# A change to a kernel

A Trainium2 kernel in raw Bass. Each change is traced through the code before it is run; then its result is given, and at the end why.

## The inputs

The reference program's inputs, by name, type and shape:

~~~text
dense_ctx: float32 [512, 16]
ids: int32 [512, 32]
tbl_0: float32 [125000, 32]
tbl_1: float32 [1250, 32]
tbl_2: float32 [12500, 32]
tbl_3: float32 [12500, 32]
tbl_4: float32 [12500, 32]
tbl_5: float32 [12500, 32]
tbl_6: float32 [1250, 32]
tbl_7: float32 [1250, 32]
tbl_8: float32 [125000, 32]
tbl_9: float32 [1000, 32]
tbl_10: float32 [1250, 32]
tbl_11: float32 [1250, 32]
tbl_12: float32 [1000, 32]
tbl_13: float32 [125000, 32]
tbl_14: float32 [125000, 32]
tbl_15: float32 [125000, 32]
tbl_16: float32 [1250, 32]
tbl_17: float32 [1250, 32]
tbl_18: float32 [125000, 32]
tbl_19: float32 [125000, 32]
tbl_20: float32 [1250, 32]
tbl_21: float32 [12500, 32]
tbl_22: float32 [1000, 32]
tbl_23: float32 [12500, 32]
tbl_24: float32 [12500, 32]
tbl_25: float32 [1250, 32]
tbl_26: float32 [1000, 32]
tbl_27: float32 [1000, 32]
tbl_28: float32 [1000, 32]
tbl_29: float32 [1250, 32]
tbl_30: float32 [1000, 32]
tbl_31: float32 [1000, 32]
W_top1: float32 [272, 512]
b_top1: float32 [512]
W_top2: float32 [512, 256]
b_top2: float32 [256]
W_top3: float32 [256, 1]
L0_rec_filter_0: float32 [1, 1024, 128]
L0_rec_filter_1: float32 [1, 4096, 128]
~~~

## The kernel

This version passes the check below. Parts that the changes do not touch are left out, as marked.

~~~python
from contextlib import ExitStack
import concourse.bass as bass
from concourse import mybir
FP32 = mybir.dt.float32
FP32R = mybir.dt.float32r
INT32 = mybir.dt.int32
ALU = mybir.AluOpType
ACT = mybir.ActivationFunctionType
B, F, D = 512, 32, 32
N1 = N2 = 128
DENSE, H1, H2 = 16, 512, 256
P = 128
BLOCKS = B // P
DC = 4
COLS = DC * P
CPB = D // DC
CHUNKS = BLOCKS * CPB
HG = COLS // N2
GROUPS = F // HG
EACH = GROUPS // 2
SHIFTS = F // 2
COPIES = P // F
UNROLL = 2
CPAIRS = DC // 2
TREE = 3
STEPS = 5
SPLIT = (1, 2, 3, 4)
DVE_PAIR = {0: (1,), 4: (2,), 8: (3,), 12: (4, 0)}
PAIR_ORDER = [step for steps in DVE_PAIR.values() for step in steps]
ACT_PAIR_HIGH = {4: 1, 8: 2, 13: 3, 16: 4}
ACT_HIGH16, DVE_LOW16 = 17, 20
PE_PRODUCT = {17: 1, 19: 2, 21: 3, 22: 0, 24: 4}
PRODUCT_ORDER = list(PE_PRODUCT.values())
FIRST_PAIRS = [1, 0, 2, 3, 4]
FIRST_ORDER = [1, 2, 3, 4, 0]
ACT_HIGH, DVE_LOW, DVE_SUM = 25, 28, 0
ACT_X0 = 21
ACT_X4 = 29
ACT_TURN, DVE_TURN = 0, 8
QUAD = 32
ACT_LEFT, DVE_FOLD = 21, 24
DVE_Z1_HALF, DVE_Z1, DVE_Z2, PE_Z2, ACT_Z2 = 8, 12, 16, 22, 25
LAST_TABLES = 6
WARM_UP = 16
def dlrm_tower(nc, ids, tables, w0_ab, w0_ba, w0_half, w1, w_top1, b_top1, w_top2, b_top2, w_top3, dense_t,
               identity, parity, x0_dram, out):
    ctx = ExitStack()
    with ctx:
        def sb(name, shape, dt=FP32):
            return ctx.enter_context(nc.sbuf_tensor(name, shape, dt))
        def sem(name):
            return ctx.enter_context(nc.semaphore(name))
        ident = sb("ident", [P, P])
        ids_sb = sb("ids_sb", [P, BLOCKS, F], INT32)
        ids_next = sb("ids_next", [P, F], INT32)
        rows_next = sb("rows_next", [P, F, D])
        rows = sb("rows", [P, BLOCKS, F, D])
        x0 = [sb(f"x0_{i}", [P, F, DC]) for i in range(2)]
        turn_in = sb("turn_in", [P, DC * F])
# ... lines 60 to 79 left out
        cur_low = [sb(f"cur_low_{i}", [P, COLS], FP32R) for i in range(2)]
        sum1 = sb("sum1", [P, BLOCKS, DC, P])
        acc = sb("acc", [P, 4, 2, N2])
        parts = [[sb(f"parts_{i}{j}", [P, EACH * HG * N2]) for j in range(2)] for i in range(2)]
        half_a = sb("half", [P, 2, 512])
        mark = sb("mark", [P, 1])
        sum2 = sb("sum2", [P, BLOCKS, DC, N2])
        wt1 = sb("wt1", [P, 2, H1])
        wt1_dense = sb("wt1_dense", [P, H1], FP32R)
        wt2 = sb("wt2", [P, H1 // P, H2])
        wt3 = sb("wt3", [P, H2 // P])
        bt1 = sb("bt1", [P, H1 // P])
        bt2 = sb("bt2", [P, H2 // P])
        dense_sb = sb("dense_sb", [P, B], FP32R)
        z1 = x4[0]
        free = w1_sb[:].rearrange("p h n -> p (h n)")
        a1 = free[:, 0:H1 // P * B].rearrange("p (k b) -> p k b", b=B)
        a2 = free[:, H1 // P * B:(H1 + H2) // P * B].rearrange("p (k b) -> p k b", b=B)
        z1_half = free[:, (H1 + H2) // P * B:][:, 0:BLOCKS * 2 * P].rearrange("p (k h b) -> p k h b", k=BLOCKS, h=2)
        half = [half_a[:], free[:, DC * 2 * N2:DC * 4 * N2].rearrange("p (t n) -> p t n", t=2)]
        left = free[:, 0:DC * 2 * N2].rearrange("p (t l n) -> p t l n", t=DC, l=2)
        z2, y_sb = pair[1], pair[0][0:1, 0:B]
        z2_half = free[:, H1 // P * B:(H1 + H2) // P * B].rearrange("p (k t n) -> p k t n", k=BLOCKS, t=2)
        z2_rows = rows_next[:].rearrange("p f d -> p (f d)")[:, 0:BLOCKS * N2].rearrange("p (k n) -> p k n", n=N2)
        first_x0 = parts[0][0][:, 0:DC * (F + SHIFTS)].rearrange("p (d f) -> p d f", d=DC)
        last_totals = acc[:, 0, :, :]
        first_totals = free[:, DC * 2 * N2:DC * 2 * N2 + 2 * N2]
        spare = free[:, (H1 + H2) // P * B:]
        first_relu, two_sums, one_sum = spare[:, 0:2 * N2], spare[:, 2 * N2:4 * N2], spare[:, 4 * N2:5 * N2]
        sum_and_third = spare[:, 5 * N2:6 * N2]
        dense_raw = [parts[0][1][:, i * 512:(i + 1) * 512] for i in range(2)]
        first_wide = [parts[1][i // 4][:, i % 4 * COLS:(i % 4 + 1) * COLS] for i in range(1 + STEPS)]
        def first_fields(step):
            first_field, field_step = (0, 0) if step < 0 else (SHIFTS, 0) if step == 0 else ((step - 1) * COPIES, 1)
            src = first_x0[:, 0, first_field:]
            return bass.AP(src.tensor, src.offset,
                           [[EACH * HG * N2, P], [F + SHIFTS, DC], [1, F], [field_step, COPIES]])
        def spread_out(step):
            return first_wide[1 + step].rearrange("p (d f i) -> p d f i", d=DC, f=F)
        bank = [ctx.enter_context(nc.psum_tensor(f"bank{i}", [P, COLS], FP32)) for i in range(8)]
        dve_bank, act_bank, cur_bank, x4_bank = bank[0:4], bank[4:6], bank[6], bank[7]
        z2_bank = cur_bank
        first_bank, warm_bank = [bank[5]] + dve_bank + [bank[4]], bank[7]
        def pair16_bank(chunk):
            if isinstance(chunk, int) and chunk == 0:
                return first_bank[FIRST_PAIRS.index(0) + 1]
            return x4_bank
        a1_bank, a2_bank, y_bank = [bank[4], bank[5], bank[7], dve_bank[0]], dve_bank[1:3], dve_bank[3]
        ids_in = sem("ids_in")
        w1_in = sem("w1_in")
        w0_in = sem("w0_in")
        top_in = sem("top_in")
        dense_in = sem("dense_in")
        dense_zeroed = sem("dense_zeroed")
        dense_high = sem("dense_high")
        dense_low = sem("dense_low")
        zeroed = sem("zeroed")
        w1_high_done = sem("w1_high_done")
        w1_low_done = sem("w1_low_done")
        w0_done = sem("w0_done")
        w0_half_high = sem("w0_half_high")
        w0_high_done = sem("w0_high_done")
        first_fields_ready = sem("first_fields_ready")
        dve_wide = sem("dve_wide")
        act_wide = sem("act_wide")
        first_turned = sem("first_turned")
        x4_copied = sem("x4_copied")
        first_gathered = [sem("first_gathered"), sem("last_gathered")]
        gathered = sem("gathered")
        ids_moved = sem("ids_moved")
        rows_ready = sem("rows_ready")
        x0_ready = sem("x0_ready")
# ... lines 152 to 164 left out
        cur_low_ready = sem("cur_low_ready")
        summed = sem("summed")
        for_dve = sem("for_dve")
        for_act = sem("for_act")
        mac = sem("mac")
        act_prod = sem("act_prod")
        added = [sem("added_a"), sem("added_b")]
        tree = sem("tree")
        left_copied = sem("left_copied")
        totalled = sem("totalled")
        last_totalled = sem("last_totalled")
        first_rectified = sem("first_rectified")
        folded = sem("folded")
        last_tree = sem("last_tree")
        last_total = sem("last_total")
        z1_step = sem("z1_step")
        z2_step = sem("z2_step")
        z2_turned = sem("z2_turned")
        z2_ready = sem("z2_ready")
        top_product = sem("top_product")
        top_relu = sem("top_relu")
        y_ready = sem("y_ready")
        y_out = sem("y_out")
        block = ctx.enter_context(nc.Block())
        MACS = HG * EACH
        PAIRS = CHUNKS * CPAIRS
        WRITES, LOADS = 2 * P // QUAD, STEPS
        def wait(eng, semaphore, value):
            if not isinstance(value, int) or value > 0:
                eng.wait_ge(semaphore, value)
        def block_of(chunk):
            if isinstance(chunk, int):
                return chunk // CPB
            return (chunk >> (CPB.bit_length() - 1)).with_bounds(min_val=0, max_val=BLOCKS - 1)
        def in_block(chunk):
            if isinstance(chunk, int):
                return chunk % CPB
            return (chunk & (CPB - 1)).with_bounds(min_val=0, max_val=CPB - 1)
        def products_before(chunk, step):
            if isinstance(chunk, int) and chunk < 2:
                return (chunk - 1) * STEPS + STEPS
            return (chunk - 1) * STEPS + PRODUCT_ORDER.index(step) + 1
        def paired_at(chunk, step):
            order = FIRST_PAIRS if isinstance(chunk, int) and chunk == 0 else PAIR_ORDER
            return chunk * STEPS + order.index(step) + 1
        def body_loop(eng, body):
            body(0, True, False)
            with eng.Fori(1, CHUNKS // UNROLL - 1) as turn:
                body(turn * UNROLL, False, False)
            body(CHUNKS - UNROLL, False, True)
        @block.sync
        def _(sp):
            sp.dma_start(ids_sb[:], ids.rearrange("(k p) f -> p k f", p=P)).then_inc(ids_in, 16)
            sp.dma_start(ident[:], identity).then_inc(w0_in, 16)
            sp.dma_start(w0_sb[:], w0_ab).then_inc(w0_in, 16)
            sp.dma_start(w0_t[:], w0_ba).then_inc(w0_in, 16)
            sp.dma_start(w0_half_sb[:], w0_half).then_inc(w0_in, 16)
            sp.dma_start(parity_sb[:], parity).then_inc(w0_in, 16)
            sp.dma_start(w1_sb[:], w1.rearrange("(h m) n -> m h n", h=F)).then_inc(w1_in, 16)
            sp.dma_start(wt1[:], w_top1[0:2 * P, :].rearrange("(k p) n -> p k n", p=P)).then_inc(top_in, 16)
            sp.dma_start(wt2[:], w_top2.rearrange("(k p) n -> p k n", p=P)).then_inc(top_in, 16)
            sp.dma_start(wt3[:], w_top3).then_inc(top_in, 16)
            sp.dma_start(bt1[:], b_top1).then_inc(top_in, 16)
            sp.dma_start(bt2[:], b_top2).then_inc(top_in, 16)
            for row in range(0, P, F):
                sp.dma_start(dense_raw[0][row:row + DENSE, :], w_top1[2 * P:, :]).then_inc(dense_in, 16)
                sp.dma_start(dense_raw[1][row:row + DENSE, :], dense_t).then_inc(dense_in, 16)
            def shift_through_dram(c, u):
                sp.wait_ge(turned_ready, c)
                to = x0_dram[u]
                for first_field, fields in ((0, F), (F, SHIFTS)):
                    if first_field > 0:
                        wait(sp, paired, (c - 1) * STEPS)
                    columns = fields * DC
                    for b in range(0, P, QUAD):
                        dst = bass.AP(to.tensor, to.offset + first_field * COLS + b,
                                      [[P, QUAD], [QUAD * P, columns // QUAD], [1, QUAD]])
                        sp.dma_start(dst, turned[b:b + QUAD, 0:columns].rearrange("i (k j) -> i k j", j=QUAD)).then_inc(
                            written, 16)
                sp.wait_ge(written, c * (WRITES * 16))
                def load(dst, first_field, field_step, done):
                    src = bass.AP(to.tensor, to.offset + first_field * COLS,
                                  [[COLS, F], [field_step * COLS, COPIES], [1, COLS]])
                    sp.dma_start(dst, src).then_inc(done, 16)
                load(x4[u][:], 0, 0, x4_loaded)
                wait(sp, loaded, (c - 1) * (LOADS * 16))
                load(shifts[u][:, 0, :], SHIFTS, 0, loaded)
                for step in range(1, STEPS):
                    load(shifts[u][:, step, :], (step - 1) * COPIES, 1, loaded)
            shift_through_dram(1, 1)
            def body(first_chunk, first, last):
                for u in range(UNROLL):
                    if not last:
                        shift_through_dram(first_chunk + u + 2, u)
            body_loop(sp, body)
            sp.wait_ge(y_ready, 1)
            sp.dma_start(out.rearrange("b o -> o b"), y_sb).then_inc(y_out, 16)
            sp.wait_ge(y_out, 16)
        @block.gpsimd
        def _(pool):
            pool.wait_ge(ids_in, 16)
            for f in range(F):
                nc.gpsimd.indirect_dma_start(
                    out=rows[:, 0, f, :], out_offset=None, in_=tables[f],
                    in_offset=bass.IndirectOffsetOnAxis(ids_sb[:, 0, f:f + 1], 0)).then_inc(
                        first_gathered[f >= F - LAST_TABLES], 16)
            def add_halves(pair_no, q):
                pool.wait_ge(act_prod, (pair_no + 1) * (2 * EACH))
                pool.wait_ge(mac, (pair_no + 1) * (2 * MACS))
                nc.gpsimd.tensor_tensor(mark[:], mark[:], mark[:], ALU.subtract)
                width = EACH * HG * N2 // 2
                for ab in range(2):
                    nc.gpsimd.dma_start(parts[q][ab][:, 0:width], parts[q][ab][:, width:2 * width],
                                        accum_op=ALU.add).then_inc(added[ab], 16)
            def sum_parts(chunk, pair_no, t):
                pool.wait_ge(added[t % 2], (pair_no + 1) * 16)
                src = parts[t // 2 % 2][t % 2]
                nc.gpsimd.tensor_tensor(half[t // 2 % 2][:, t % 2, :], src[:, 0:512], src[:, 512:1024], ALU.add).then_inc(tree, 1)
            def sum_halves(chunk, pair_no, t):
                if t % DC == 0:
                    pool.wait_ge(totalled, chunk + 1)
                pool.wait_ge(tree, pair_no * TREE + 2)
                nc.gpsimd.tensor_tensor(left[:, t % DC:t % DC + 2, :, :].rearrange("p t l n -> p t (l n)"),
                                        half[t // 2 % 2][:, :, 0:256], half[t // 2 % 2][:, :, 256:512], ALU.add).then_inc(tree, 1)
            def pair_lows(c, which):
                for i in which:
                    step = SPLIT[i]
                    pool.wait_ge(pair_high_done, (c - 1) * len(SPLIT) + i + 1)
                    nc.gpsimd.tensor_tensor(pair_low[step - 1][:], pair[step - 1], pair_high[step][:].bitcast(FP32),
                                            ALU.subtract).then_inc(pair_low_done, 1)
            tiles = CPB * DC
            rows_at = tiles - 2 * DC - 7
            EARLY = F * (tiles - 1 - rows_at) // tiles
# ... lines 298 to 302 left out
            def gather(f):
                nc.gpsimd.indirect_dma_start(
                    out=rows_next[:, f, :], out_offset=None, in_=tables[f],
                    in_offset=bass.IndirectOffsetOnAxis(ids_next[:, f:f + 1], 0)).then_inc(gathered, 16)
            def fetch_ids(k):
                nc.gpsimd.tensor_copy(ids_next[:], ids_sb[:, bass.ds(k, 1), :].rearrange(
                    "p o f -> p (o f)")).then_inc(ids_moved, 1)
                pool.wait_ge(ids_moved, k)
# ... lines 311 to 344 left out
            block_body(BLOCKS - 1, False, False)
            pool.wait_ge(tree, (PAIRS - 1) * TREE)
            nc.gpsimd.tensor_tensor(first_totals.rearrange("p (t n) -> p t n", t=2), left[:, 0:2, 0, :],
                                    left[:, 0:2, 1, :], ALU.add).then_inc(last_totalled, 1)
# ... lines 349 to 351 left out
            nc.gpsimd.tensor_tensor(two_sums, last_sums[:, 0:2 * N2], last_sums[:, 2 * N2:],
                                    ALU.add).then_inc(last_tree, 1)
            pool.wait_ge(first_rectified, 1)
            pool.wait_ge(last_tree, 1)
            nc.gpsimd.tensor_tensor(two_sums, two_sums, first_relu, ALU.add).then_inc(last_tree, 1)
            pool.wait_ge(last_tree, 2)
            nc.gpsimd.tensor_tensor(one_sum, two_sums[:, 0:N2], two_sums[:, N2:], ALU.add).then_inc(last_tree, 1)
        def rows_of(c):
            return rows[:, bass.ds(block_of(c), 1), :, bass.ds(in_block(c) * DC, DC)].rearrange("p o f d -> p (o f) d")
        def act_x0_waits(act, c):
            wait(act, act_prod, (c - 1) * (2 * EACH * CPAIRS))
            wait(act, mac, (c - 1) * (2 * MACS * CPAIRS))
        def act_x0(act, c, u):
            nc.scalar.copy(x0[u][:], rows_of(c)).then_inc(x0_ready, 1)
        def act_turn_waits(act, c):
            act.wait_ge(rows_ready, block_of(c) + 1)
            wait(act, turned_ready, c - 1)
        def act_turn(act, c):
            nc.scalar.copy(turn_in[:].rearrange("p (f d) -> p f d", d=DC), rows_of(c)).then_inc(turn_ready, 1)
        def act_x4(act, c, u):
            act.wait_ge(x4_loaded, c * 16)
            act.wait_ge(paired, c * STEPS)
            wait(act, folded, c - 2)
            nc.scalar.copy(x4_bank[:], x4[u][:]).then_inc(x4_ready, 1)
        def act_left(act, c, halves_before):
            act.wait_ge(tree, (c + 1) * (CPAIRS * TREE))
            act.wait_ge(low16, halves_before)
            nc.scalar.copy(x4_bank[:].rearrange("p (t n) -> p t n", t=DC), left[:, :, 0, :]).then_inc(left_copied, 1)
        def act_pair_high(act, c, step):
            act.wait_ge(paired, paired_at(c, step))
            nc.scalar.copy(pair_high[step][:], pair[step - 1]).then_inc(pair_high_done, 1)
        def act_high16(act, c):
            act.wait_ge(paired, paired_at(c, 0))
            wait(act, multiplied, products_before(c, 0))
            nc.scalar.copy(pair16_hl[:], pair16_bank(c)[:]).then_inc(high16, 1)
        def act_high(act, c, u):
            act.wait_ge(multiplied, (c + 1) * STEPS)
            wait(act, for_dve, (c - 1) * (2 * EACH * CPAIRS))
            nc.scalar.activation(cur_high[u][:], cur_bank[:], ACT.Relu).then_inc(cur_high_ready, 1)
        def act_spread(step):
            nc.scalar.copy(spread_out(step), first_fields(step)).then_inc(act_wide, 1)
        @block.scalar
        def _(act):
            act.wait_ge(w0_in, 5 * 16)
            nc.scalar.copy(w0_half_r[:], w0_half_sb[:]).then_inc(w0_half_high, 1)
            act.wait_ge(w0_done, 1)
            nc.scalar.copy(w0_high[:], w0_sb[:, SPLIT[0] - 1:SPLIT[-1], :]).then_inc(w0_high_done, 1)
            act.wait_ge(w1_in, 16)
            nc.scalar.copy(w1_high[:], w1_sb[:].rearrange("m h n -> m (h n)")).then_inc(w1_high_done, 1)
            act.wait_ge(dense_in, 8 * 16)
            act.wait_ge(dense_zeroed, 2)
            for row in range(0, P, F):
                for raw, split in zip(dense_raw, (wt1_dense, dense_sb)):
                    nc.scalar.copy(split[row:row + DENSE, :], raw[row:row + DENSE, :]).then_inc(dense_high, 1)
            act_turn_waits(act, 1)
            act_turn(act, 1)
            act.wait_ge(first_fields_ready, 3)
            act_spread(2)
            act.wait_ge(first_turned, 1)
            nc.scalar.copy(x4[0][:], first_bank[0][:]).then_inc(x4_copied, 1)
            act_spread(3)
            act_spread(4)
# ... lines 414 to 416 left out
            act_x4(act, 1, 1)
            def body(first_chunk, first, last):
                for u in range(UNROLL):
                    c = first_chunk + u
                    for q in range(CPAIRS):
# ... lines 422 to 424 left out
                        for e in range(EACH):
                            for ab in range(2):
                                slot = q * 2 * GROUPS + 4 * e + ab
                                if slot == ACT_X0 and not (last and u == UNROLL - 1):
                                    act_x0_waits(act, c + 1)
                                if slot == ACT_TURN and not last:
                                    act_turn_waits(act, c + 2)
                                if e == 0:
                                    wait(act, tree, (pair_no - 2) * TREE + ab + 1)
                                act.wait_ge(for_act, (pair_no * EACH + e) * 2 + ab + 1)
                                for i in range(HG):
                                    h, at = 2 * e * HG + i, (e * HG + i) * N2
                                    ins = nc.scalar.activation(
                                        parts[q][ab][:, at:at + N2], act_bank[ab][:, i * N2:(i + 1) * N2],
                                        ACT.Copy, scale=x0[u][:, h, 2 * q + ab:2 * q + ab + 1])
                                ins.then_inc(act_prod, 1)
                                if slot == ACT_X0 and not (last and u == UNROLL - 1):
                                    act_x0(act, c + 1, 1 - u)
                                if slot in ACT_PAIR_HIGH and not (last and u == UNROLL - 1):
                                    act_pair_high(act, c + 1, ACT_PAIR_HIGH[slot])
                                if slot == ACT_HIGH16 and not (last and u == UNROLL - 1):
                                    act_high16(act, c + 1)
                                if slot == ACT_HIGH and not (last and u == UNROLL - 1):
                                    act_high(act, c + 1, 1 - u)
                                if slot == ACT_TURN and not last:
                                    act_turn(act, c + 2)
                                if slot == ACT_LEFT and not (first and u == 0):
                                    act_left(act, c - 1, CHUNKS if last and u == UNROLL - 1 else c + 2)
                                if slot == ACT_X4 and not last:
                                    act_x4(act, c + 2, u)
                                if slot == ACT_Z2 and last and u == UNROLL - 1:
                                    act.wait_ge(z2_turned, 1)
                                    nc.scalar.copy(z2[:, 0:B - P], z2_bank[:, 0:B - P]).then_inc(z2_ready, 1)
            body_loop(act, body)
            act.wait_ge(last_totalled, 1)
            act.wait_ge(z1_step, 2)
            nc.scalar.activation(first_relu, first_totals, ACT.Relu).then_inc(first_rectified, 1)
            act.wait_ge(z2_turned, 2)
            nc.scalar.copy(z2[:, B - P:], z2_bank[:, B - P:]).then_inc(z2_ready, 1)
            act.wait_ge(top_in, 5 * 16)
            for i in range(H1 // P):
                act.wait_ge(top_product, i + 1)
                nc.scalar.activation(a1[:, i, :], a1_bank[i][:], ACT.Relu,
                                     bias=bt1[:, i:i + 1]).then_inc(top_relu, 1)
            for i in range(H2 // P):
                act.wait_ge(top_product, H1 // P + i + 1)
                nc.scalar.activation(a2[:, i, :], a2_bank[i][:], ACT.Relu,
                                     bias=bt2[:, i:i + 1]).then_inc(top_relu, 1)
            act.wait_ge(top_product, H1 // P + H2 // P + 1)
            nc.scalar.copy(y_sb, y_bank[0:1, :]).then_inc(y_ready, 1)
        def dve_pair(dve, c, u, step):
            fields, shifted = x4_bank[:], shifts[u][:, step, :]
            if isinstance(c, int) and c == 0:
                i = FIRST_PAIRS.index(step) + 1
                dve.wait_ge(first_turned, 1 + i)
                dve.wait_ge(x4_copied, 1)
                fields, shifted = first_bank[i][:], x4[u][:]
            else:
                dve.wait_ge(loaded, c * (LOADS * 16))
                dve.wait_ge(x4_ready, c)
            if step == 0:
                dst = pair16_bank(c)
            else:
                wait(dve, multiplied, products_before(c, step))
                dst = pair[step - 1]
            nc.vector.tensor_tensor(dst[:], fields, shifted, ALU.mult).then_inc(paired, 1)
        def dve_turn(dve, c):
            dve.wait_ge(turn_ready, c)
            wait(dve, written, (c - 1) * (WRITES * 16))
            nc.vector.transpose(turned[:], turn_in[:]).then_inc(turned_ready, 1)
        def dve_low16(dve, c):
            dve.wait_ge(high16, c + 1)
            nc.vector.tensor_tensor(pair16_hl[P // 2:, :], pair16_bank(c)[P // 2:, :], pair16_hl[P // 2:, :].bitcast(FP32),
                                    ALU.subtract).then_inc(low16, 1)
        def dve_low(dve, c, u):
            dve.wait_ge(cur_high_ready, c + 1)
            wait(dve, for_dve, (c - 1) * (2 * EACH * CPAIRS))
            nc.vector.scalar_tensor_tensor(
                out=cur_low[u][:], in0=cur_bank[:], scalar=0.0, in1=cur_high[u][:].bitcast(FP32),
                op0=ALU.max, op1=ALU.subtract).then_inc(cur_low_ready, 1)
        def dve_sum(dve, c):
            s1 = sum1[:, bass.ds(block_of(c), 1), :, :].rearrange("p o d b -> p (o d b)")
            wait(dve, summed, c)
            nc.vector.scalar_tensor_tensor(
                out=s1, in0=cur_bank[:], scalar=0.0, in1=s1, op0=ALU.max, op1=ALU.add).then_inc(summed, 1)
        def dve_z2(dve, first_block, end_block):
            dve.wait_ge(folded, end_block * CPB)
            n = slice(first_block, end_block)
            nc.vector.tensor_tensor(z2_half[:, n, :, :], sum2[:, n, 0:2, :], sum2[:, n, 2:4, :],
                                    ALU.add).then_inc(z2_step, 1)
            dve.wait_ge(z2_step, 1 if first_block == 0 else 3)
            nc.vector.tensor_tensor(z2_rows[:, n, :], z2_half[:, n, 0, :], z2_half[:, n, 1, :],
                                    ALU.add).then_inc(z2_step, 1)
        def block_sum(k):
            return sum2[:, bass.ds(k, 1), :, :].rearrange("p o t n -> p (o t n)")
        def dve_fold(dve, c, k):
            dve.wait_ge(left_copied, c + 1)
            totals = x4_bank[:].rearrange("p (t n) -> p t n", t=DC)
            nc.vector.tensor_tensor(totals, totals, left[:, :, 1, :], ALU.add).then_inc(totalled, 1)
            dve.wait_ge(totalled, c + 2)
            nc.vector.scalar_tensor_tensor(out=block_sum(k), in0=x4_bank[:], scalar=0.0, in1=block_sum(k), op0=ALU.max,
                                           op1=ALU.add).then_inc(folded, 1)
        @block.vector
        def _(dve):
# ... lines 529 to 545 left out
            nc.vector.tensor_tensor(w1_low[:], w1_sb[:].rearrange("m h n -> m (h n)"), w1_high[:].bitcast(FP32),
                                    ALU.subtract).then_inc(w1_low_done, 1)
            nc.vector.memset(wt1_dense[:].bitcast(FP32), 0.0).then_inc(dense_zeroed, 1)
            nc.vector.memset(dense_sb[:].bitcast(FP32), 0.0).then_inc(dense_zeroed, 1)
            dve.wait_ge(dense_high, 8)
            for raw, split, rows_low in zip(dense_raw, (wt1_dense, dense_sb), ((2 * F, 3 * F), (F, 3 * F))):
                for row in rows_low:
                    at = slice(row, row + DENSE)
# ... lines 554 to 556 left out
            def first_copy(to, first_field, end_field):
                nc.vector.tensor_copy(
                    first_x0[:, :, to:to + end_field - first_field],
                    rows[:, 0, first_field:end_field, 0:DC].rearrange("p f d -> p d f")).then_inc(first_fields_ready, 1)
# ... lines 561 to 572 left out
            dve_low(dve, 0, 0)
            def body(first_chunk, first, last):
                for u in range(UNROLL):
                    c = first_chunk + u
                    for q in range(CPAIRS):
                        pair_no = c * CPAIRS + q
                        for e in range(EACH):
# ... lines 580 to 605 left out
                            for n in range(e * HG, (e + 1) * HG):
                                for ab in range(2):
# ... lines 608 to 612 left out
                                    else:
                                        dve.wait_ge(mac, pair_no * (2 * MACS) + 2 * n + ab - 1)
                                    if n == MACS - 1:
                                        dst = parts[q][ab][:, 0:N2]
                                    nc.vector.scalar_tensor_tensor(
                                        out=dst, in0=dve_bank[e % 2 * 2 + ab][:, i * N2:(i + 1) * N2],
                                        scalar=x0[u][:, h, 2 * q + ab:2 * q + ab + 1], in1=before, op0=ALU.mult,
                                        op1=ALU.add).then_inc(mac, 1)
            body_loop(dve, body)
            dve.wait_ge(act_prod, PAIRS * (2 * EACH))
            dve.wait_ge(mac, PAIRS * (2 * MACS))
            for ab in range(2):
                nc.vector.tensor_reduce(last_totals[:, ab, :], parts[CPAIRS - 1][ab].rearrange("p (h n) -> p n h", n=N2),
# ... lines 626 to 628 left out
            nc.vector.scalar_tensor_tensor(out=sum_and_third, in0=last_totals[:, 0, :], scalar=0.0, in1=one_sum,
                                           op0=ALU.max, op1=ALU.add).then_inc(z2_step, 1)
            dve.wait_ge(last_total, 2)
            dve.wait_ge(z2_step, 3)
            nc.vector.scalar_tensor_tensor(out=z2_rows[:, BLOCKS - 1, :], in0=last_totals[:, 1, :], scalar=0.0,
                                           in1=sum_and_third, op0=ALU.max, op1=ALU.add).then_inc(z2_step, 1)
        def pe_product(pe, c, step, order=PRODUCT_ORDER):
            if step == order[0]:
# ... lines 637 to 649 left out
            for i, (filters, products) in enumerate(terms):
                ins = nc.tensor.matmul(cur_bank[:], filters, products, start=step == order[0] and i == 0,
                                       stop=step == order[-1] and i == len(terms) - 1)
            ins.then_inc(multiplied, 1)
        def pe_z2(pe, first_block, end_block):
            pe.wait_ge(z2_step, 2 if first_block == 0 else 4)
            for k in range(first_block, end_block):
                ins = nc.tensor.transpose(z2_bank[:, k * P:(k + 1) * P], z2_rows[:, k, :], ident[:])
            ins.then_inc(z2_turned, 1)
        def keep_busy(count, to):
            for _ in range(count):
                nc.tensor.matmul(to[:], w1_high[:, 0:P], w1_high[:, 0:COLS], start=True, stop=True)
        @block.tensor
        def _(pe):
            pe.wait_ge(w0_in, 5 * 16)
# ... lines 665 to 668 left out
            for i, step in enumerate([-1] + FIRST_PAIRS):
# ... lines 670 to 673 left out
                for d in range(DC):
                    ins = nc.tensor.transpose(first_bank[i][:, d * P:(d + 1) * P],
                                              first_wide[1 + step][:, d * P:(d + 1) * P], ident[:])
                ins.then_inc(first_turned, 1)
            for step in FIRST_ORDER:
                pe_product(pe, 0, step, FIRST_ORDER)
            def body(first_chunk, first, last):
                for u in range(UNROLL):
                    c = first_chunk + u
                    for q in range(CPAIRS):
                        pair_no = c * CPAIRS + q
                        for e in range(EACH):
                            for ab, kind in ((0, 0), (0, 1), (1, 0), (1, 1)):
                                g = 2 * e + kind
                                if kind == 0:
                                    dst, ready = act_bank[ab], for_act
                                    wait(pe, act_prod, (pair_no * EACH + e - 1) * 2 + ab + 1)
                                else:
                                    dst, ready = dve_bank[e % 2 * 2 + ab], for_dve
                                    wait(pe, mac, (pair_no * EACH + e - 1) * (2 * HG))
                                t = 2 * q + ab
                                cols, fields = slice(t * P, (t + 1) * P), slice(g * COLS, (g + 1) * COLS)
                                slot = q * 2 * GROUPS + 4 * e + 2 * ab + kind
                                if slot == 0:
                                    pe.wait_ge(cur_high_ready, c + 1)
                                def product(cur_half, w1_half, **flags):
                                    return nc.tensor.matmul(dst[:], cur_half[u][:, cols], w1_half[:, fields], **flags)
                                product(cur_high, w1_high, start=True, stop=False)
                                if slot == 1:
                                    pe.wait_ge(cur_low_ready, c + 1)
                                    nc.tensor.matmul(act_bank[0][:], cur_low[u][:, 0:P], w1_high[:, 0:COLS],
                                                     start=False, stop=True).then_inc(for_act, 1)
                                product(cur_high, w1_low, start=False, stop=False)
                                if slot > 0:
                                    product(cur_low, w1_high, start=False, stop=True).then_inc(ready, 1)
                                if slot in PE_PRODUCT and not (last and u == UNROLL - 1):
                                    pe_product(pe, c + 1, PE_PRODUCT[slot])
                                if slot == PE_Z2 and last and u == UNROLL - 1:
                                    pe_z2(pe, 0, BLOCKS - 1)
            body_loop(pe, body)
            pe.wait_ge(top_in, 5 * 16)
            pe.wait_ge(dense_low, 4)
            pe.wait_ge(z1_step, 2)
            pe.wait_ge(act_prod, PAIRS * (2 * EACH))
            for i in range(H1 // P):
                n = slice(i * P, (i + 1) * P)
                if a1_bank[i] is x4_bank:
                    pe.wait_ge(folded, CHUNKS - 1)
                if i == H1 // P - 1:
                    pe.wait_ge(mac, PAIRS * (2 * MACS) - 2 * HG)
                nc.tensor.matmul(a1_bank[i][:], wt1[:, 0, n], z1[:], start=True, stop=False)
                nc.tensor.matmul(a1_bank[i][:], wt1_dense[:, n], dense_sb[:], start=False, stop=False)
            pe.wait_ge(z2_ready, 1)
            for i in range(H1 // P):
                nc.tensor.matmul(a1_bank[i][:, 0:B - P], wt1[:, 1, i * P:(i + 1) * P], z2[:, 0:B - P], start=False,
                                 stop=False)
            pe_z2(pe, BLOCKS - 1, BLOCKS)
            pe.wait_ge(z2_ready, 2)
            for i in range(H1 // P):
                n = slice(i * P, (i + 1) * P)
                nc.tensor.matmul(a1_bank[i][:, B - P:], wt1[:, 1, n], z2[:, B - P:], start=False,
                                 stop=True).then_inc(top_product, 1)
            for i in range(H2 // P):
                for k in range(H1 // P):
                    if i == 0:
                        pe.wait_ge(top_relu, k + 1)
                    ins = nc.tensor.matmul(a2_bank[i][:], wt2[:, k, i * P:(i + 1) * P], a1[:, k, :],
                                           start=k == 0, stop=k == H1 // P - 1)
                ins.then_inc(top_product, 1)
            for k in range(H2 // P):
                pe.wait_ge(top_relu, H1 // P + k + 1)
                ins = nc.tensor.matmul(y_bank[0:1, :], wt3[:, k:k + 1], a2[:, k, :], start=k == 0,
                                       stop=k == H2 // P - 1)
            ins.then_inc(top_product, 1)
def kernel(**inputs):
    import numpy as np
    import concourse.bacc as bacc
    from concourse.bass_utils import run_bass_kernel_spmd
    f0 = np.asarray(inputs["L0_rec_filter_0"]).reshape(F, F, N1)
    h, shift = np.arange(F)[:, None], np.arange(SHIFTS)[None, :]
    partner = (h + shift) % F
    def by_step(w):
        w = w.reshape(F, STEPS - 1, COPIES, N1).transpose(0, 2, 1, 3)
        return np.ascontiguousarray(w.reshape(P, STEPS - 1, N1))
    back = f0[partner, h]
    back[:, 0] = 0
    low_h = np.arange(F) % SHIFTS
    both = np.stack([f0[low_h, low_h + SHIFTS]] * 2 + [f0[low_h + SHIFTS, low_h]] * 2, axis=1)
    odd = np.arange(P) % 2
    arrays = {
        "ids_dram": np.ascontiguousarray(inputs["ids"]),
        "w0_ab_dram": by_step(f0[h, partner]),
        "w0_ba_dram": by_step(back),
        "w0_half_dram": np.ascontiguousarray(both.reshape(P, N1)),
        "parity_dram": np.stack([odd, 1 - 2 * odd], axis=1).astype(np.float32),
        "w1_dram": np.asarray(inputs["L0_rec_filter_1"]).reshape(F * N1, N2),
        "w_top1_dram": np.asarray(inputs["W_top1"]),
        "b_top1_dram": np.ascontiguousarray(np.asarray(inputs["b_top1"]).reshape(H1 // P, P).T),
        "w_top2_dram": np.asarray(inputs["W_top2"]),
        "b_top2_dram": np.ascontiguousarray(np.asarray(inputs["b_top2"]).reshape(H2 // P, P).T),
        "w_top3_dram": np.ascontiguousarray(np.asarray(inputs["W_top3"]).reshape(H2 // P, P).T),
        "dense_dram": np.ascontiguousarray(np.asarray(inputs["dense_ctx"]).T),
        "identity_dram": np.eye(P, dtype=np.float32),
    }
    for f in range(F):
        arrays[f"table_{f}_dram"] = np.asarray(inputs[f"tbl_{f}"])
    nc = bacc.Bacc("TRN2", target_bir_lowering=False, num_devices=1)
    ap = {n: nc.dram_tensor(n, a.shape, mybir.dt.from_np(a.dtype), kind="ExternalInput").ap()
          for n, a in arrays.items()}
    out = nc.dram_tensor("y_dram", (B, 1), FP32, kind="ExternalOutput").ap()
    x0_dram = nc.dram_tensor("x0_scratch", (2, F + SHIFTS, COLS), FP32, kind="Internal").ap()
    dlrm_tower(nc, ap["ids_dram"], [ap[f"table_{f}_dram"] for f in range(F)], ap["w0_ab_dram"], ap["w0_ba_dram"],
               ap["w0_half_dram"], ap["w1_dram"], ap["w_top1_dram"], ap["b_top1_dram"], ap["w_top2_dram"],
               ap["b_top2_dram"], ap["w_top3_dram"], ap["dense_dram"], ap["identity_dram"], ap["parity_dram"],
               x0_dram, out)
    r = run_bass_kernel_spmd(nc, [arrays], core_ids=[0])
    return r.results[0]["y_dram"]
~~~

## The check

Each version is built for the chip and then run in the instruction-level simulator with its race detector on. The run must end, and the outputs must be finite and agree with the reference within bounds. A version can fail by a data race, a semaphore race, a deadlock, NaN or inf, wrong values, a read of memory that it has not written, or a refusal by the build. The simulator fills memory that was never written with NaN and refuses most reads of bytes that still belong to an earlier tile. The race detector takes semaphore waits and drains, with what follows from them, as order. Queue order serves between TensorE's matmuls and transposes, except in the row-tile case below; on another engine it does not order a compute instruction's write after an earlier compute instruction's read, whatever the distance. It also counts as data races, when nothing orders them, two engines on one PSUM bank and 32-partition quadrant, reads included; two matmuls from different row tiles of one tiling mode into one bank and quadrant; and two Pool instructions in which different Q7 cores both read or both write the same 16 partitions, the cores being counted from each operand's start partition. A wait on an engine's compute instruction covers its earlier compute instructions. Most reads of SBUF or PSUM bytes last written under another tensor's name are refused, padding included.

## Change 1, to the kernel above

~~~diff
--- before.py
+++ after.py
@@ -11,6 +11,7 @@
 DENSE, H1, H2 = 16, 512, 256
 P = 128
 BLOCKS = B // P
+THREE = B - P
 DC = 4
 COLS = DC * P
 CPB = D // DC
@@ -124,7 +125,10 @@
             if isinstance(chunk, int) and chunk == 0:
                 return first_bank[FIRST_PAIRS.index(0) + 1]
             return x4_bank
-        a1_bank, a2_bank, y_bank = [bank[4], bank[5], bank[7], dve_bank[0]], dve_bank[1:3], dve_bank[3]
+        a1_bank, last_a1_bank = [bank[4], bank[5], bank[7], dve_bank[0]], dve_bank[1:4] + [cur_bank]
+        a2_bank, last_a2_bank = act_bank, [dve_bank[0], act_bank[1]]
+        last_z2_bank = x4_bank
+        y_bank, last_y_bank = act_bank[0], x4_bank
         ids_in = sem("ids_in")
         w1_in = sem("w1_in")
         w0_in = sem("w0_in")
@@ -186,6 +190,7 @@
         y_ready = sem("y_ready")
         y_out = sem("y_out")
         block = ctx.enter_context(nc.Block())
+        THREE_PRODUCTS = H1 // P + H2 // P
         MACS = HG * EACH
         PAIRS = CHUNKS * CPAIRS
         WRITES, LOADS = 2 * P // QUAD, STEPS
@@ -257,7 +262,7 @@
                     if not last:
                         shift_through_dram(first_chunk + u + 2, u)
             body_loop(sp, body)
-            sp.wait_ge(y_ready, 1)
+            sp.wait_ge(y_ready, 2)
             sp.dma_start(out.rearrange("b o -> o b"), y_sb).then_inc(y_out, 16)
             sp.wait_ge(y_out, 16)
         @block.gpsimd
@@ -459,19 +464,31 @@
             act.wait_ge(last_totalled, 1)
             act.wait_ge(z1_step, 2)
             nc.scalar.activation(first_relu, first_totals, ACT.Relu).then_inc(first_rectified, 1)
-            act.wait_ge(z2_turned, 2)
-            nc.scalar.copy(z2[:, B - P:], z2_bank[:, B - P:]).then_inc(z2_ready, 1)
+            three, last = slice(0, THREE), slice(THREE, B)
             act.wait_ge(top_in, 5 * 16)
+            act.wait_ge(first_rectified, 1)
             for i in range(H1 // P):
                 act.wait_ge(top_product, i + 1)
-                nc.scalar.activation(a1[:, i, :], a1_bank[i][:], ACT.Relu,
+                nc.scalar.activation(a1[:, i, three], a1_bank[i][:, three], ACT.Relu,
                                      bias=bt1[:, i:i + 1]).then_inc(top_relu, 1)
+            act.wait_ge(z2_turned, 2)
+            nc.scalar.copy(z2[:, last], last_z2_bank[:, 0:P]).then_inc(z2_ready, 1)
             for i in range(H2 // P):
                 act.wait_ge(top_product, H1 // P + i + 1)
-                nc.scalar.activation(a2[:, i, :], a2_bank[i][:], ACT.Relu,
+                nc.scalar.activation(a2[:, i, three], a2_bank[i][:, three], ACT.Relu,
                                      bias=bt2[:, i:i + 1]).then_inc(top_relu, 1)
-            act.wait_ge(top_product, H1 // P + H2 // P + 1)
-            nc.scalar.copy(y_sb, y_bank[0:1, :]).then_inc(y_ready, 1)
+            for i in range(H1 // P):
+                act.wait_ge(top_product, THREE_PRODUCTS + i + 1)
+                nc.scalar.activation(a1[:, i, last], last_a1_bank[i][:, 0:P], ACT.Relu,
+                                     bias=bt1[:, i:i + 1]).then_inc(top_relu, 1)
+            act.wait_ge(top_product, THREE_PRODUCTS + H1 // P + 1)
+            nc.scalar.copy(y_sb[:, three], y_bank[0:1, three]).then_inc(y_ready, 1)
+            for i in range(H2 // P):
+                act.wait_ge(top_product, THREE_PRODUCTS + H1 // P + 1 + i + 1)
+                nc.scalar.activation(a2[:, i, last], last_a2_bank[i][:, 0:P], ACT.Relu,
+                                     bias=bt2[:, i:i + 1]).then_inc(top_relu, 1)
+            act.wait_ge(top_product, 2 * THREE_PRODUCTS + 2)
+            nc.scalar.copy(y_sb[:, last], last_y_bank[0:1, 0:P]).then_inc(y_ready, 1)
         def dve_pair(dve, c, u, step):
             fields, shifted = x4_bank[:], shifts[u][:, step, :]
             if isinstance(c, int) and c == 0:
@@ -715,36 +732,48 @@
             pe.wait_ge(dense_low, 4)
             pe.wait_ge(z1_step, 2)
             pe.wait_ge(act_prod, PAIRS * (2 * EACH))
+            three, last = slice(0, THREE), slice(THREE, B)
+            def top1_known(dst, i, columns):
+                n = slice(i * P, (i + 1) * P)
+                nc.tensor.matmul(dst, wt1[:, 0, n], z1[:, columns], start=True, stop=False)
+                nc.tensor.matmul(dst, wt1_dense[:, n], dense_sb[:, columns], start=False, stop=False)
+            def top2(dst, m, columns, relus_before):
+                for i in range(H1 // P):
+                    pe.wait_ge(top_relu, relus_before + i + 1)
+                    ins = nc.tensor.matmul(dst, wt2[:, i, m * P:(m + 1) * P], a1[:, i, columns], start=i == 0,
+                                           stop=i == H1 // P - 1)
+                ins.then_inc(top_product, 1)
+            def top3(dst, columns, relus_before):
+                for i in range(H2 // P):
+                    pe.wait_ge(top_relu, relus_before + i + 1)
+                    ins = nc.tensor.matmul(dst, wt3[:, i:i + 1], a2[:, i, columns], start=i == 0,
+                                           stop=i == H2 // P - 1)
+                ins.then_inc(top_product, 1)
             for i in range(H1 // P):
-                n = slice(i * P, (i + 1) * P)
                 if a1_bank[i] is x4_bank:
                     pe.wait_ge(folded, CHUNKS - 1)
                 if i == H1 // P - 1:
                     pe.wait_ge(mac, PAIRS * (2 * MACS) - 2 * HG)
-                nc.tensor.matmul(a1_bank[i][:], wt1[:, 0, n], z1[:], start=True, stop=False)
-                nc.tensor.matmul(a1_bank[i][:], wt1_dense[:, n], dense_sb[:], start=False, stop=False)
+                top1_known(a1_bank[i][:, three], i, three)
             pe.wait_ge(z2_ready, 1)
             for i in range(H1 // P):
-                nc.tensor.matmul(a1_bank[i][:, 0:B - P], wt1[:, 1, i * P:(i + 1) * P], z2[:, 0:B - P], start=False,
-                                 stop=False)
-            pe_z2(pe, BLOCKS - 1, BLOCKS)
+                nc.tensor.matmul(a1_bank[i][:, three], wt1[:, 1, i * P:(i + 1) * P], z2[:, three], start=False,
+                                 stop=True).then_inc(top_product, 1)
+            pe.wait_ge(mac, PAIRS * (2 * MACS))
+            for i in range(H1 // P):
+                top1_known(last_a1_bank[i][:, 0:P], i, last)
+            top2(a2_bank[0][:, three], 0, three, 0)
+            pe.wait_ge(z2_step, 4)
+            nc.tensor.transpose(last_z2_bank[:, 0:P], z2_rows[:, BLOCKS - 1, :], ident[:]).then_inc(z2_turned, 1)
+            top2(a2_bank[1][:, three], 1, three, 0)
             pe.wait_ge(z2_ready, 2)
             for i in range(H1 // P):
-                n = slice(i * P, (i + 1) * P)
-                nc.tensor.matmul(a1_bank[i][:, B - P:], wt1[:, 1, n], z2[:, B - P:], start=False,
+                nc.tensor.matmul(last_a1_bank[i][:, 0:P], wt1[:, 1, i * P:(i + 1) * P], z2[:, last], start=False,
                                  stop=True).then_inc(top_product, 1)
-            for i in range(H2 // P):
-                for k in range(H1 // P):
-                    if i == 0:
-                        pe.wait_ge(top_relu, k + 1)
-                    ins = nc.tensor.matmul(a2_bank[i][:], wt2[:, k, i * P:(i + 1) * P], a1[:, k, :],
-                                           start=k == 0, stop=k == H1 // P - 1)
-                ins.then_inc(top_product, 1)
-            for k in range(H2 // P):
-                pe.wait_ge(top_relu, H1 // P + k + 1)
-                ins = nc.tensor.matmul(y_bank[0:1, :], wt3[:, k:k + 1], a2[:, k, :], start=k == 0,
-                                       stop=k == H2 // P - 1)
-            ins.then_inc(top_product, 1)
+            top3(y_bank[0:1, three], three, H1 // P)
+            top2(last_a2_bank[0][:, 0:P], 0, last, THREE_PRODUCTS)
+            top2(last_a2_bank[1][:, 0:P], 1, last, THREE_PRODUCTS)
+            top3(last_y_bank[0:1, 0:P], last, THREE_PRODUCTS + H1 // P)
 def kernel(**inputs):
     import numpy as np
     import concourse.bacc as bacc
~~~

### Trace

1. Hunks in order.
- Adds `THREE = B - P` = 384.
- Banks: `a1_bank` = 4, 5, 7, 0 (unchanged); `last_a1_bank` = 1, 2, 3, 6; `a2_bank` = 4, 5; `last_a2_bank` = 0, 5; `last_z2_bank` = 7; `y_bank` = 4; `last_y_bank` = 7.
- Adds `THREE_PRODUCTS` = 4 + 2 = 6.
- SP waits for `y_ready` 2.
- ACT tail: split into columns 0:384 and 384:512, new wait `first_rectified` 1; touches `a1`, `a2`, `z2`, `y_sb`.
- PE tail: the same split through `top1_known`, `top2`, `top3`; a direct transpose replaces the second `pe_z2`; new wait on the full `mac` count.

2. Counts. `top_product`: 1-4 a1 three (banks 4, 5, 7, 0); 5, 6 a2 three (4, 5); 7-10 a1 last (1, 2, 3, 6); 11 y three (4); 12, 13 a2 last (0, 5); 14 y last (7). ACT waits 1-4, 5-6, 7-10, 11, 12-13 and 2·6+2 = 14, which match. `top_relu`: 1-4 a1 three, 5-6 a2 three, 7-10 a1 last, 11-12 a2 last. PE waits 1-4 (`top2` three), 5-6 (`top3`, `relus_before` 4), 7-10 and 11-12 (6+4+1, +2), which match. Each semaphore has one incrementing engine. `y_ready` ends at 2, `z2_ready` and `z2_turned` at 2.

3. Deadlock? ACT's a1 relus need only `top_product` 1-4, which need `z2_ready` 1 from the body. `z2_turned` 2 needs the transpose, behind `top_relu` 4 and `z2_step` 4. That needs `one_sum` from Pool, which needs `first_rectified`, issued ahead of the relus. Product 6 needs only `top_relu` 4. The z2 copy stands before the a2 relus on ACT, so `z2_ready` 2 arrives. Products 11 to 14 wait on relus that wait on lower products. No cycle forms.

4. Bank 4. ACT reads a1 as relu 1. `top2(a2_bank[0][:, three], 0, three, 0)` waits `top_relu` 1 before its first matmul. ACT reads a2 as relu 5 after product 5. `top3(y_bank[0:1, three], three, H1 // P)` waits `top_relu` 5 first. The y copy waits 11, and nothing writes bank 4 later.

5. Bank 5. a1 is read as relu 2; PE has waited `top_relu` 4 in the first `top2` before the second writes. a2 is read as relu 6; `last_a2_bank[1]` is written after waits on 7-10. ACT reads after 13.

6. Bank 7. `folded` 31 (`CHUNKS - 1`) precedes the first write as before. Relu 3 reads it; the transpose comes after PE's wait on `top_relu` 4. ACT copies after `z2_turned` 2, columns 0:128, which the transpose wrote. `last_y_bank` is written after `z2_ready` 2. The Trainium skill, "PSUM — Partial Sum Buffer", states that a `first_mm` clears the bits of the whole bank; no group is open in bank 7 at the transpose, since product 3 closed it.

7. Banks 0-3 and 6. Bank 0: relu 4 precedes `last_a2_bank[0]`, which waits 7. Banks 1-3: DVE's mac reads end at the full count, 64·128 = 8192 (PAIRS = 32·2, MACS = 4·4 = 16 gives 2·MACS = 32, so the count is 64·32 = 2048; the 8192 is corrected to 2048), and `pe.wait_ge(mac, PAIRS * (2 * MACS))` stands before the writes. The groups in 1, 2, 3, 6 stay open while PE writes only 4, 7, 5. Bank 6: ACT's z2 copy is covered by `z2_ready` 1. DVE reads `cur_bank` in `dve_low` and `dve_sum`; the printed `pe_z2` writes that bank in the body already, and the full `mac` wait covers earlier DVE instructions.

8. SBUF aliases in `free`, the place where timing moved. `a1[:, i, three]` covers columns 512i to 512i+384. `left` is 0:1024, `first_totals` 1024:1280, `half[1]` 1024:2048, `a2` and `z2_half` 2048:3072, `spare` from 3072. In the old code the a1 relus stood behind `z2_turned` 2, hence behind `z2_step` 4 and the whole Pool tail. They now depend on `top_product` i+1, `last_totalled` 1, `first_rectified` 1.

9. `left` (a1 i = 0, 1). Pool's last printed read is the instruction that raises `last_totalled`, which ACT waits for; this covers Pool's earlier `sum_halves` too. DVE's last read is `dve_fold` of chunk 30; PE waits `folded` 31 before any product is raised. ACT's own `act_left` read is covered by `first_rectified`, a wait on a later ACT instruction.

10. `first_totals` (a1 i = 2, 1024:1408). ACT reads it for `first_relu` and then overwrites it, a same-engine write after read that queue order does not cover. `act.wait_ge(first_rectified, 1)` closes it. Pool's write is covered by `last_totalled`.

11. Does Pool touch 1024:2048 after `last_totalled`? `half[t // 2 % 2]` of the last pair is not formed through `sum_parts`: the tail waits `tree` for `PAIRS - 1` pairs, and DVE reduces `parts[CPAIRS - 1]` directly. Pair 62 has q = 0, so it uses `half_a` and fills `left[:, 0:2]`, consistent with `first_totals` reusing the `half[1]` columns. The later printed Pool instructions write `two_sums` and `one_sum` in `spare` and read `last_sums`. `last_sums` is defined in lines 349 to 351, which are left out. The printed operand has width 512, and its place is not shown.

12. `a2` over `z2_half`. `dve_z2` accesses it up to the increments of `z2_step`; the printed tail gives 3 and 4 to the two `scalar_tensor_tensor` instructions, so `dve_z2` gives 1 and 2. ACT writes a2 only after `z2_turned` 2, behind `z2_step` 4. Matmuls read `w1_high` and `w1_low`, not `w1_sb`.

13. `y_sb` is `pair[0][0:1, 0:B]`, written after product 11, far behind the body's readers through `mac`, `z2_step` 4 and PE order. The two copies write disjoint columns, and the DMA waits for both. `z2[:, last]` is written while PE's reads touched only `three`. `a1[:, i, last]` and `a2[:, i, last]` are disjoint from the `three` columns that PE may still read, and each is written before its read by the counts of step 2.

14. Values and legality. Each column group receives the same three terms as before, with `start=True` on the first. Outputs of 384 and 128 fp32 columns fit one bank. The Trainium skill, "TensorE: Matmul & The Clock Gate", states that matmuls start and end in program order, so an increment on a group's last matmul covers the group. No memory is added.

15. Weighing. Counts agree, no cycle exists, and every bank reuse has a wait on the previous reader. The riskiest new access is the earlier ACT write of `a1` over `left` and `first_totals`, closed by `act.wait_ge(last_totalled, 1)`, `act.wait_ge(first_rectified, 1)` and PE's `folded` wait. The residual risk is a data race with `last_sums`, whose place is not printed. The forecast is a pass.

Verdict before the run: it passes the check (chance of passing: 80 in 100).

### Result

The version passed the check.

## Why change 1 passed

A near version failed with a data race:

~~~text
PsumBankConflict: PSUM bank conflict (core 0): Activation READ(bank5) and the earlier PE WRITE(bank5) both use PSUM bank 5, partitions 0-31, and nothing orders them: the earlier instruction is PE instruction #3557 and engine Activation is only synchronized with PE instructions through #3552.
Prior Instruction I-5191 :  PE Matmult wait:S[top_relu]>=5 out=[dt.float32@bank5_set:[[512, 1], [1, 384]]] in=[dt.float32@w1_sb_set+2048:[[4096, 128], [1, 384]], dt.float32@wt3_set:[[2, 128], [1, 1]]] start_tensor_calc=True stop_tensor_calc=False tile_size=(128, 32) tile_position=(0, 0) 
[cut]
~~~

From that version to this one:

~~~diff
--- before.py
+++ after.py
@@ -127,7 +127,7 @@
             return x4_bank
         a1_bank, last_a1_bank = [bank[4], bank[5], bank[7], dve_bank[0]], dve_bank[1:4] + [cur_bank]
-        a2_bank, last_a2_bank = act_bank, [dve_bank[0], act_bank[0]]
+        a2_bank, last_a2_bank = act_bank, [dve_bank[0], act_bank[1]]
         last_z2_bank = x4_bank
-        y_bank, last_y_bank = act_bank[1], x4_bank
+        y_bank, last_y_bank = act_bank[0], x4_bank
         ids_in = sem("ids_in")
         w1_in = sem("w1_in")
~~~

The weakest place is the first matmul of `top3(y_bank[0:1, three], three, H1 // P)`. It waits for `top_relu` 5, the relu that reads `a2_bank[0]` (bank 4). The relu that reads `a2_bank[1]` (bank 5) is number 6 and is not covered. With `y_bank` = `act_bank[0]`, the write lands in the bank whose reader the wait covers.

The near version had `y_bank` = `act_bank[1]`. Its message names that matmul: I-5191, `wait:S[top_relu]>=5`, output in `bank5`, inputs `wt3_set` and `w1_sb_set+2048` (`a2[:, 0, three]`). The ACT read is cut from the message. The counts identify it as relu 6, whose latest wait on PE is `top_product` 6: the four matmuls of products 7 to 10 stand between the last matmul of product 6 and I-5191, which fits #3552 and #3557. The other ACT reads of bank 5 in the tail are ordered: relu 2 by PE's waits, the y copy by `top_product` 11. Neither side waits on the other.

The rule comes from the message: two engines on one bank and quadrant need an order. The Trainium skill, "PSUM — Partial Sum Buffer", agrees: such overlap raises a collision error and can corrupt data.

The other changed line follows. The `y_sb[:, three]` copy reads bank 4 after relu 10, beyond PE's waits on 7 to 10, so `last_a2_bank[1]` moves to bank 5, whose last reader is relu 6. Moving `y_bank` alone would leave that copy unordered (not run). Neither version was shown on a chip.

The trace in hindsight. Steps 4 and 5 decided it: `top3` waits `top_relu` 5 before writing bank 4, and bank 5 is rewritten after relu 6.

Step 3 is false twice. "need only `top_product` 1-4": the relus also stand behind `last_totalled` 1, `z1_step` 2, `top_in` 80 and `first_rectified` 1. "Product 6 needs only `top_relu` 4": it also stands behind `mac` 2048 and `z2_step` 4. Step 7's "8192" is 2048, corrected in place. Step 12's "not `w1_sb`" does not hold for `top2` and `top3`: they read `a1` and `a2`, which lie in `w1_sb`, as the input `w1_sb_set+2048` in the message shows.

Steps 7 (place of `dve_sum`), 11 (`half_a`, `last_sums`) and 12 (`z2_step` 1 and 2) rested on left-out lines. The pass settles the `last_sums` doubt for the simulator. Step 15 ranked the `a1` write riskiest; the near failure lay in the bank choice.

To carry over. When a change reassigns PSUM banks in a chain of matmul groups and activations, take the first matmul of each group and compare the counts that PE has waited for by then with the count raised by the last reader of its destination bank. A wait that covers the matmul's SBUF input may not cover that reader.
